# A change to a kernel

A Trainium2 kernel in Tile for eight cores. Each change is traced through the code before it is run; then its result is given, and at the end why.

## The inputs

From the reference program:

~~~python
kernel_name = 'mk_seq_preln_d1_jaxref_r8_38cda3'
_drawn_inputs = setup_float32
def setup_float32(seed: int=0):
    np.random.seed(seed)
    _w = jnp.asarray
    def _L0_attn_setup():
        import jax, jax.numpy as jnp
        import numpy as np
        HEADS, D_MODEL, D_V = (16, 128, 64)
        D_K = D_MODEL // HEADS
        key = jax.random.key(0)
        k1, k2, k3, k4, k5 = jax.random.split(key, 5)
        B, T = (2, 256)
        s = 1.0 / np.sqrt(D_MODEL)
        return {'x': jax.random.normal(k1, (B, T, D_MODEL), dtype=jnp.float32), 'Wq': jax.random.normal(k2, (D_MODEL, HEADS * D_K), dtype=jnp.float32) * s, 'Wk': jax.random.normal(k3, (D_MODEL, HEADS * D_K), dtype=jnp.float32) * s, 'Wv': jax.random.normal(k4, (D_MODEL, HEADS * D_V), dtype=jnp.float32) * s, 'Wo': jax.random.normal(k5, (HEADS * D_V, D_MODEL), dtype=jnp.float32) * (1.0 / np.sqrt(HEADS * D_V))}
    _L0_attn_in = _L0_attn_setup()
    def _L0_ffn_setup():
        import jax, jax.numpy as jnp
        import numpy as np
        NUM_EXPERTS = 8
        EXPERT_CAPACITY = 2.0
        key = jax.random.key(0)
        k1, k2, k3, k4 = jax.random.split(key, 4)
        B, T, C, H, E = (4, 512, 128, 512, NUM_EXPERTS)
        x = jax.random.normal(k1, (B, T, C), jnp.float32)
        gate_w = jax.random.normal(k2, (C, E), jnp.float32) * 0.02
        w1 = jax.random.normal(k3, (E, C, H), jnp.float32) * 0.02
        w2 = jax.random.normal(k4, (E, H, C), jnp.float32) * 0.02
        return {'x': x, 'gate_w': gate_w, 'w1': w1, 'w2': w2}
    _L0_ffn_in = _L0_ffn_setup()
    _d = {'L0_attn_x': _L0_attn_in['x'], 'L0_attn_Wq': _L0_attn_in['Wq'], 'L0_attn_Wk': _L0_attn_in['Wk'], 'L0_attn_Wv': _L0_attn_in['Wv'], 'L0_attn_Wo': _L0_attn_in['Wo'], 'L0_ffn_gate_w': _L0_ffn_in['gate_w'], 'L0_ffn_w1': _L0_ffn_in['w1'], 'L0_ffn_w2': _L0_ffn_in['w2']}
    _x0 = _d['L0_attn_x']
    _d['L0_attn_x'] = jax.random.normal(jax.random.fold_in(jax.random.key(0), 1), (16, 256, 128), dtype=_x0.dtype)
    del _x0
    return _d
def setup_float32(seed=0):
    import zlib
    import numpy as np
    out = dict(_drawn_inputs(seed))
    spreads = {}
    factors = {'L0_ffn_gate_w': 5.358, 'L0_ffn_w1': 4.79, 'L0_ffn_w2': 4.711}
    for name, (base, spread) in spreads.items():
        noise = np.random.default_rng([zlib.crc32(name.encode()), seed]).standard_normal(out[name].shape)
        drawn = base * np.exp(spread * noise) if base else spread * noise
        out[name] = jnp.asarray(drawn.astype(out[name].dtype))
    for name, factor in factors.items():
        out[name] = (out[name] * factor).astype(out[name].dtype)
    return out
def setup_inputs():
    return {k: jnp.asarray(v).astype(jnp.bfloat16) for k, v in setup_float32(0).items()}
~~~

## The kernel

This version passes the check below. Parts that the changes do not touch are left out, as marked.

~~~python
import numpy as np
import ml_dtypes
import concourse.bass as bass
from concourse import mybir
F32 = mybir.dt.float32
BF = mybir.dt.bfloat16
I32 = mybir.dt.int32
ALU = mybir.AluOpType
ACT = mybir.ActivationFunctionType
AX = mybir.AxisListType
PSUM = bass.MemoryType.PSUM
D = 128
H = 16
DV = 64
# ... lines 15 to 21 stand in the diff
    i = np.arange(128)
    ident = np.eye(128, dtype=np.float32)
    slot = np.arange(CAP)
    iota = np.stack([slot, slot, 2 * slot - 255, 2 * slot - 255], axis=1).reshape(1, 4 * CAP)
    iota = np.broadcast_to(iota, (128, 4 * CAP)).astype(np.float32)
    mean = np.full((128, 128), 1.0 / 128, np.float32)
    cb = np.concatenate([ident, mean, iota], axis=1).astype(ml_dtypes.bfloat16)
    qm = np.stack([((i // 8) % 4 == j) for j in range(4)], axis=1).astype(np.float32)
    eps = np.full((128, 1), 1e-5, np.float32)
    tie = np.stack([255 - 2 * i, 254 - 2 * i], axis=1).astype(np.int32)
    tie = np.repeat(tie[:, :, None], E, axis=2).reshape(128, 16).view(np.float32)
    hsum = ((i[:, None] // 8) == np.arange(H)[None, :]).astype(np.float32)
    cf = np.concatenate([qm, eps, tie, hsum, ident], axis=1).astype(np.float32)
    return nc.inline_tensor(np.ascontiguousarray(cb), name="cb"), nc.inline_tensor(np.ascontiguousarray(cf), name="cf")
def kernel(tc, ins, outs):
    nc = tc.nc
    x = ins["L0_attn_x"]
    out = outs[0]
    cb_d, cf_d = _consts(nc)
    V, A, G, T, S_ = nc.vector, nc.scalar, nc.gpsimd, nc.tensor, nc.sync
    with (
        tc.tile_pool(name="w", bufs=1) as wp,
        tc.tile_pool(name="pt", bufs=6) as ptp,
        tc.tile_pool(name="s", bufs=2) as sp,
        tc.tile_pool(name="ct", bufs=5) as ctp,
        tc.tile_pool(name="htp", bufs=5) as htp,
        tc.tile_pool(name="sl", bufs=1) as slp,
        tc.tile_pool(name="cx", bufs=2, space=PSUM) as pcx,
        tc.tile_pool(name="yy", bufs=1, space=PSUM) as py,
        tc.tile_pool(name="ms", bufs=1, space=PSUM) as pms,
    ):
        sc_cm = tc.tile_pool(name="sc", bufs=2, space=PSUM, reuse_waits="tile")
        psc = sc_cm.__enter__()
        def bank(pool, shape, dt, name):
            t = pool.tile([128, 2048 // (2 if dt == BF else 4)], dt, name=name)
            n = int(np.prod(shape[1:]))
            v = t[0 : shape[0], 0:n]
            if len(shape) == 3:
                v = v.rearrange("p (a b) -> p a b", b=shape[2])
            elif len(shape) == 4:
                v = v.rearrange("p (a b c) -> p a b c", b=shape[2], c=shape[3])
            return v
        A.preload_act_table_set("natural_log_exp_and_others")
        x_sb = wp.tile([128, 4, D], BF, name="x_sb")
        xp = wp.tile([128, 4, D], BF, name="xp")
        cb = wp.tile([128, 512], BF, name="cb")
        cf = wp.tile([128, 37], F32, name="cf")
        wq = wp.tile([128, 128], BF, name="wq")
        wk = wp.tile([128, 128], BF, name="wk")
        wv = wp.tile([128, H * DV], BF, name="wv")
        wo = wp.tile([128, 4, 2, D], BF, name="wo")
        gw = wp.tile([128, E], BF, name="gw")
# ... lines 74 to 77 left out
        A.dma_start(out=cf[:], in_=cf_d[:, 0:37])
        G.dma_start(out=cb[:, 0:128], in_=cb_d[:, 0:128])
# ... lines 80 to 96 left out
        eps = cf[:, 4:5]
        hsum = cf[:, 21:37]
        tie = cf[:, 5:21].rearrange("p (a e) -> p a e", e=E)
        identf_t = wp.tile([128, 128], F32, name="identf")
        S_.dma_start(out=identf_t[:], in_=cf_d[:, 37:165])
        identf = identf_t[:]
        def stats(src, tag):
            st = sp.tile([128, 2, 6], F32, name="st" + tag)
            mv = sp.tile([128, 2, 2], F32, name="mv" + tag)
            lv = sp.tile([128, 2], F32, name="lv" + tag)
            rs = sp.tile([128, 2], F32, name="rs" + tag)
# ... lines 108 to 120 left out
        zz = wp.tile([128, 512], BF, name="zz")
        V.memset(zz[:], 0.0)
        dum = wp.tile([128, 1], F32, name="dum")
        neg = wp.tile([128, 1], F32, name="neg")
        V.memset(neg[:], -1.0)
        kq = wp.tile([128, 2, 2, 256], BF, name="kq")
        xres = wp.tile([128, 4, D], F32, name="xres")
        qm = wp.tile([128, 4, 512], BF, name="qm")
        v = wp.tile([128, 4, H, DV + 1], BF, name="v")
        x2 = wp.tile([128, 4, D], F32, name="x2")
        G.memset(v[:, :, :, DV : DV + 1], 1.0)
        xnT = [None, None]
        def warm(n):
            dm = psc.tile([128, 2, 512], F32, name="sc")[:, 0, :]
# ... lines 135 to 141 left out
            xnb[b] = sp.tile([128, 2, D], BF, name="xn")
            apply(xnb[b], lambda i: x_sb[:, 2 * b + i, :], *lnst[b])
        def ln_transpose(b, pool, name):
            tp = bank(pool, [128, 2, 128], BF, name)
# ... lines 146 to 153 left out
        def q_mask(b, j, src, eng=None):
# ... lines 155 to 169 left out
        def scores(b, j, half):
            sc = psc.tile([128, 2, 512], F32, name="sc")
            t0 = b * 256
            for u in range(2):
                g = half * 2 + u
                rows = slice(32 * g, 32 * g + 32)
                T.matmul(sc[:, u, 128:384], lhsT=kq[rows, b, 0, 0:128], rhs=qm[rows, j, t0 : t0 + 256], start=True, stop=True)
                T.matmul(sc[:, u, 0:128], lhsT=kq[rows, b, 0, 128:256], rhs=qm[rows, j, t0 + 128 : t0 + 256], start=True, stop=True)
            return sc
        def probs(sc):
            pt = ptp.tile([128, 2, 384], BF, name="pt")
            A.activation(pt[:], sc[:, :, 0:384], ACT.Exp, scale=8.0 ** -0.5)
            dg = pt[:, :, 0:256].rearrange("p a (k q) -> p a k q", q=128)
            G.affine_select(
                out=dg, in_=dg, pattern=[[0, 2], [0, 2], [1, 128]], compare_op=ALU.is_ge, fill=0.0, base=0, channel_multiplier=-1,
            )
            return pt
        def ctx_mm(b, j, pts, pool=None, nm="cx", guard=None):
            cxs = []
            for q in range(2):
                raw = (pool or pcx).tile([128, 512], F32, name=nm)
                cx = raw[:, 0 : 4 * (DV + 1)].rearrange("p (a b) -> p a b", b=DV + 1)
                if guard is not None and q == 0:
                    T.matmul(raw[0:1, 320 : 320 + H], lhsT=guard[:], rhs=hsum, start=True, stop=True)
                    T.matmul(raw[:, 344 : 344 + E], lhsT=mean, rhs=gw[:], start=True, stop=True)
                    cxs.append((raw[0:1, 320 : 320 + H], raw[:, 344 : 344 + E]))
                for g in range(4):
                    h = 4 * g + j
                    pt, u = pts[g // 2], g % 2
                    if q == 0:
                        T.matmul(cx[:, g, :], lhsT=pt[:, u, 128:256], rhs=v[:, 2 * b, h, :], start=True, stop=True)
                    else:
                        T.matmul(cx[:, g, :], lhsT=pt[:, u, 256:384], rhs=v[:, 2 * b, h, :], start=True, stop=False)
                        T.matmul(cx[:, g, :], lhsT=pt[:, u, 0:128], rhs=v[:, 2 * b + 1, h, :], start=False, stop=True)
                cxs.append(cx)
            return cxs
        def norm(cxs):
            cn = sp.tile([128, 2, 4, DV], BF, name="cn")
            rd = sp.tile([128, 2, 4], F32, name="rd")
            for q in range(2):
                V.reciprocal(rd[:, q], cxs[q][:, :, DV])
            for q in range(2):
                V.tensor_tensor(out=cn[:, q], in0=cxs[q][:, :, 0:DV], in1=rd[:, q].unsqueeze(2).to_broadcast([128, 4, DV]), op=ALU.mult)
            return cn
        def ctx_tr(cn):
            tp = bank(pms, [128, 2, 256], BF, "ms")
            for q in range(2):
                for pr in range(2):
                    T.transpose(tp[:, pr, 128 * q : 128 * q + 128], cn[:, q, 2 * pr : 2 * pr + 2, :].rearrange("p a d -> p (a d)"), ident)
            return tp
        def ct_ev(tp, eng=None):
            ct = ctp.tile([128, 2, 256], BF, name="ct")
            (A.copy if eng is A else V.tensor_copy)(ct[:], tp)
            return ct
        def wo_mm(y, j, ct):
            for q in range(2):
                for pr in range(2):
                    T.matmul(
# ... lines 228 to 290 stand in the diff
            for w in range(2):
                e = 4 * qd + 2 * u + w
# ... lines 293 to 321 stand in the diff
                in0=iota.unsqueeze(1).to_broadcast([128, 2, CAP, 4]),
                in1=st["vb", qd][:].unsqueeze(2).to_broadcast([128, 2, CAP, 4]), op=ALU.is_equal,
            )
        def gather(st, qd, pool, nm):
            xb = pool.tile([128, 512], F32, name=nm)
# ... lines 327 to 343 stand in the diff
                for i in range(2):
                    for u in range(2):
                        T.transpose(tp[64 * u : 64 * u + 64, c, 128 * i : 128 * i + 128], st["S"][:, qd, i, :, 2 * c + u], ident)
            st["tp", qd] = tp
        def s_ev(st, qd, eng):
            evac(eng, st["spt"][:, 2 * qd : 2 * qd + 2, :], st["tp", qd])
        def h_mm(st, qd, half, dst):
            for w in range(2):
# ... lines 352 to 364 stand in the diff
                    T.matmul(op[:, i, :], lhsT=st["spt"][:, c, 128 * i : 128 * i + 128], rhs=st["ys"][:, c, :], start=(c == 0 and i == 0), stop=(c == 3), skip_group_check=True)
        def o_add(b, op, eng=None):
            (eng or V).tensor_tensor(out=o_sb[b][:], in0=op.rearrange("p a c -> p (a c)"), in1=x2[:, 2 * b : 2 * b + 2, :].rearrange("p a c -> p (a c)"), op=ALU.add)
        SAFE = 60.0
        safe_bits = int(np.float32(SAFE * 8.0 ** 0.5).view(np.int32))
        absm = wp.tile([128, 2, 2], F32, name="absm")
        def guard_max(b):
            V.tensor_reduce(out=absm[:, b, :], in_=kq[:, b], axis=AX.X, op=ALU.max, apply_absolute_value=True)
        def guard_prod():
            mx = wp.tile([128, 2], F32, name="gmx")
            V.tensor_tensor(out=mx[:], in0=absm[:, 0, :], in1=absm[:, 1, :], op=ALU.max)
            pr = wp.tile([128, 1], F32, name="gpr")
            V.tensor_tensor(out=pr[:], in0=mx[:, 0:1], in1=mx[:, 1:2], op=ALU.mult)
            return pr
        def slow_attention():
            sl = lambda shape, dt, name: slp.tile(shape, dt, name=name)
            cm = sl([128, 2, 256], F32, "scm")
            G.memset(cm[:], 0.0)
            for qb in range(2):
                G.affine_select(out=cm[:, qb, :], in_=cm[:, qb, :], pattern=[[-1, 256]], compare_op=ALU.is_ge, fill=-3e38, base=qb, channel_multiplier=2)
            wos = sl([64, H, D], BF, "swos")
            S_.dma_start(out=wos[:], in_=ins["L0_attn_Wo"].rearrange("(h d) c -> d h c", d=DV))
            with tc.For_i(0, 2, 1) as b, tc.For_i(0, 2, 1) as qb, tc.For_i(0, H, 1) as h:
                qh = sl([128, 128], BF, "sqh")
                kk = sl([128, 256], BF, "skk")
                vh = sl([128, 2, DV], BF, "svh")
                wh = sl([64, D], BF, "swh")
                V.tensor_tensor(out=qh[:], in0=kq[:].rearrange("p b w (t k) -> p b w k t", k=2)[:, bass.ds(b, 1), 1, bass.ds(qb, 1), :].rearrange("p a o t -> p (a o t)"), in1=hsum[:, bass.ds(h, 1)].to_broadcast([128, 128]), op=ALU.mult)
                V.tensor_copy(kk[:], kq[:, bass.ds(b, 1), 0, :].rearrange("p a t -> p (a t)"))
                V.tensor_copy(vh[:], v[:, bass.ds(2 * b, 2), bass.ds(h, 1), 0:DV].rearrange("p a o d -> p a (o d)"))
                V.tensor_copy(wh[:], wos[:, bass.ds(h, 1), :].rearrange("p a c -> p (a c)"))
                sps = bank(pcx, [128, 256], F32, "cx")
                T.matmul(sps, lhsT=qh[:], rhs=kk[:], start=True, stop=True)
                ss = sl([128, 256], F32, "ss")
                V.scalar_tensor_tensor(out=ss[:], in0=sps, scalar=8.0 ** -0.5, in1=cm[:, bass.ds(qb, 1), :].rearrange("p a t -> p (a t)"), op0=ALU.mult, op1=ALU.add)
                nm = sl([128, 1], F32, "snm")
                V.tensor_reduce(out=nm[:], in_=ss[:], axis=AX.X, op=ALU.max, negate=True)
                den = sl([128, 1], F32, "sden")
                A.activation(ss[:], ss[:], ACT.Exp, bias=nm[:], accum_out=den[:])
                rd = sl([128, 1], F32, "srd")
                V.reciprocal(rd[:], den[:])
                pn = sl([128, 256], BF, "spn")
                V.tensor_scalar(out=pn[:], in0=ss[:], scalar1=rd[:], scalar2=None, op0=ALU.mult)
                tp = bank(pms, [128, 2, 128], BF, "ms")
                for k in range(2):
                    T.transpose(tp[:, k, :], pn[:, 128 * k : 128 * k + 128], ident)
                pT = sl([128, 2, 128], BF, "spT")
                V.tensor_copy(pT[:], tp)
                cps = bank(pcx, [DV, 128], F32, "cx")
                for k in range(2):
                    T.matmul(cps, lhsT=vh[:, k, :], rhs=pT[:, k, :], start=(k == 0), stop=(k == 1))
# ... lines 416 to 421 left out
        def run(g, n=99):
            for _ in range(n):
                if next(g, 1) == 1:
                    return
        ALLE = {mybir.EngineType.PE, mybir.EngineType.Activation, mybir.EngineType.DVE, mybir.EngineType.Pool}
        states = [{}, {}]
        gwc = wp.tile([128, E], F32, name="gwc")
        with tc.manual_schedule(engines=ALLE), nc.allow_low_precision(reason="integer counts of at most 256 are exact in bf16"):
# ... lines 430 to 438 left out
            v00 = v_mm(0, 0, py, "yy")
            v01 = v_mm(0, 1, pms, "ms")
# ... lines 441 to 446 left out
            seq = [(b, j, h) for b in range(2) for j in range(4) for h in range(2)]
            sc = [scores(*seq[0]), scores(*seq[1])]
            v11 = v_mm(1, 1, pcx, "cx")
            v10 = v_mm(1, 0, py, "yy")
            pt = {}
# ... lines 452 to 464 left out
            cts = {}
            x2v = lambda b: x2[:, 2 * b : 2 * b + 2, :]
# ... lines 467 to 470 left out
            def more(k):
                if k < 16:
                    sc.append(scores(*seq[k]))
            dm = bank(pcx, [128, 512], F32, "cx")
            for _ in range(1):
                T.matmul(dm, lhsT=zz[:, 0:128], rhs=zz[:], start=True, stop=True)
            cn = None
            FILL = 2
            XV = {0: (2, 0), 1: (2, 1), 2: (3, 0), 3: (3, 1)}
            def wo_step(J):
                wo_mm(y, J % 4, cts[J])
                if 0 < J < 3:
                    for _ in range(FILL):
                        T.matmul(ybank[:, 256:512], lhsT=zz[:, 0:128], rhs=zz[:, 0:256], start=False, stop=False, skip_group_check=True)
            for J in range(4):
                more(2 * J + 4)
                tp = ctx_tr(cn) if J else None
                cxs = ctx_mm(0, J, [pt[2 * J], pt[2 * J + 1]], guard=gpr if J == 2 else None)
                if J == 2:
                    gsum, mp = cxs.pop(0)
                if J:
                    cts[J - 1] = ct_ev(tp)
                pt[2 * J + 3] = probs(sc.pop(0))
                if J == 0:
                    kqp = bank(py, [128, 2, 256], F32, "yy")
                    for i, w in enumerate((wk, wq)):
                        T.matmul(kqp[:, i, :], lhsT=w[:], rhs=xnT[1][:].rearrange("p a b -> p (a b)"), start=True, stop=True)
                vps = v_mm(*XV[J], pms, "ms")
                if J == 1:
                    ybank = py.tile([128, 512], F32, name="yy")
                    y = ybank[:, 0:256].rearrange("p (a c) -> p a c", c=D)
                if J:
                    wo_step(J - 1)
                more(2 * J + 5)
                pt[2 * J + 4] = probs(sc.pop(0))
                if J == 0:
                    A.copy(kq[:, 1], kqp)
                v_ev(*XV[J], vps, A)
                if J in (2, 3):
                    for k in (2 * J - 4, 2 * J - 3):
                        G.tensor_copy(xres[:, k, :], xp[:, k, :])
                if J in (0, 1):
                    q_mask(1, 2 * J, kq[:, 1, 1, :], G)
                    q_mask(1, 2 * J + 1, kq[:, 1, 1, :], G)
                cn = norm(cxs)
                if J == 0:
                    guard_max(0)
                if J == 1:
                    guard_max(1)
                    gpr = guard_prod()
                if J == 2:
                    fl = wp.tile([1, 1], F32, name="gfl")
                    V.tensor_reduce(out=fl[:], in_=gsum, axis=AX.X, op=ALU.max)
                    V.tensor_tensor(out=gwc[:], in0=gw[:], in1=mp, op=ALU.subtract)
            pt[11] = probs(sc.pop(0))
            bad = nc.values_load(fl[:].bitcast(I32), min_val=0, max_val=2 ** 31 - 1)
            with tc.If(bad > safe_bits, preferred_fallthrough_block=True):
                slow_attention()
                V.memset(v[:, :, :, 0:DV], 0.0)
                V.memset(kq[:], 0.0)
                V.memset(qm[:], 0.0)
                for k in (8, 9, 10, 11):
# ... lines 533 to 675 stand in the diff
            for b in range(2):
                cc.remote_dma_broadcast_einops(every[b][:], o_sb[b][:], remote_sem=cc.sems[b], repeat="R p f -> S p R f")
            for b in range(2):
                cc.wait_inc(cc.sems[b], 16, acquire=[every[b][:]])
                nc.sync.dma_start(out=ov[b], in_=every[b][:])
~~~

## The check

Each version is built for the chip and then run in the instruction-level simulator with its race detector on. The run must end, and the outputs must be finite and agree with the reference within bounds. A version can fail by a data race, a semaphore race, a deadlock, NaN or inf, wrong values, a read of memory that it has not written, or a refusal by the build. The simulator fills memory that was never written with NaN and refuses most reads of bytes that still belong to an earlier tile. Tile gives a tile its slot at its first write; tiles of one tag take their slots in the order in which the code first writes them, while other ready work may be reordered; a deadlock over slots is found when the kernel is built. The race detector takes semaphore waits and drains, with what follows from them, as order. Queue order serves between TensorE's matmuls and transposes, except in the row-tile case below; on another engine it does not order a compute instruction's write after an earlier compute instruction's read, whatever the distance. It also counts as data races, when nothing orders them, two engines on one PSUM bank and 32-partition quadrant, reads included; two matmuls from different row tiles of one tiling mode into one bank and quadrant; and two Pool instructions in which different Q7 cores both read or both write the same 16 partitions, the cores being counted from each operand's start partition. A wait on an engine's compute instruction covers its earlier compute instructions. Most reads of SBUF or PSUM bytes last written under another tensor's name are refused, padding included.

## Change 1, to the kernel above

~~~diff
--- before.py
+++ after.py
@@ -15,7 +15,17 @@
 E = 8
 HID = 512
 CAP = 64
-ACT_E = (2, 3, 6, 7)
+ON_ACT = ()
+ON_DVE = ()
+ORDER = (
+    "tr3 S12 ct3 ctx4 e12 S13 na4 wo3 e13 nb4 S14 sel12 x20 ctx5 e14 sel13 bn0 tr4 T0 nb5 S15 xT0 sel14 ct4 lv0 e15 gate0 na5 xc0 mx0 rs0 ctx6 "
+    "sel15 sb0 tr5 na6 xn0 wo4 ex0 ct5 nb6 wo5 sm0 ctx7 rr0 p0 tr6 key0 na7 pb0 kb000 nk0 ct6 kb001 nb7 cV002 wo6 cA003 tr7 cV001 kb011 cA001 ct7 "
+    "cA000 cV000 wo7 cV003 cA011 x21 cA012 kb010 bn1 cA010 T1 cA002 cV010 xc1 lv1 cV013 xT1 oh00 rs1 cA013 gate1 xn1 cV011 cV012 gat00 mx1 oh01 "
+    "str00 xi00 sb1 gat01 sev00 ex1 h001 tbl sm1 h000 rr1 p1 str01 key1 pb1 nk1 kb100 sev01 xi01 ge001 cV102 cV100 ge000 kb101 cV101 kb110 cV103 "
+    "cA100 y000 cA101 cV112 cA102 kb111 cV113 cV111 cA103 y001 cV110 cA111 h011 oh10 cA113 h010 ye00 gat10 ge010 cb00 ge011 y010 xi10 y011 cA112 "
+    "cA110 str10 ye01 h100 oh11 cb01 sev10 ge100 h101 oa0 gat11 ge101 y100 xi11 y101 h110 ye10 h111 ge110 str11 ge111 y110 sev11 y111 cb10 ye11 "
+    "cb11 oa1 "
+).split()
 def input_shard_spec():
     return {"L0_attn_x": (("core_a", "core_b", "hbm"), None, None)}
 def _consts(nc):
@@ -228,63 +238,6 @@
                         y[:, q, :], lhsT=ct[:, pr, q : q + 255 : 2], rhs=wo[:, j, pr, :],
                         start=(j == 0 and pr == 0 and q == 0), stop=(j == 3 and pr == 1), skip_group_check=True,
                     )
-        def chain(b, st, pool, pname):
-            x2b = lambda i: x2[:, 2 * b + i, :]
-            sb = lambda shape, dt, name: sp.tile(shape, dt, name=name)
-            xn2 = sb([128, 2, D], BF, "xn2")
-            bst, mv, lv, rs = sb([128, 2, 6], F32, "st2"), sb([128, 2, 2], F32, "mv2"), sb([128, 2], F32, "lv2"), sb([128, 2], F32, "rs2")
-            tp = bank(pool, [128, 2, 128], F32, pname)
-            for i in range(2):
-                T.transpose(tp[:, i, :], x2b(i), identf)
-            x2T = sb([128, 2, 128], F32, "x2T")
-            yield
-            for i in range(2):
-                V.bn_stats(out=bst[:, i, :], in_=x2b(i))
-            for i in range(2):
-                V.bn_aggr(out=mv[:, i, :], in_=bst[:, i, :])
-            A.copy(x2T[:], tp)
-            yield
-            gp = bank(pool, [128, 2, E], F32, pname)
-            for i in range(2):
-                T.matmul(gp[:, i, :], lhsT=x2T[:, i, :], rhs=gwc[:], start=True, stop=True)
-            A.activation(lv[:], mv[:, :, 1], ACT.Ln, bias=eps)
-            A.activation(rs[:], lv[:], ACT.Exp, scale=-0.5)
-            yield
-            mx = sb([128, 2], F32, "mx")
-            V.tensor_reduce(out=mx[:], in_=gp, axis=AX.X, op=ALU.max)
-            yield
-            ex = sb([128, 2, E], F32, "ex")
-            for i in range(2):
-                V.tensor_scalar(out=ex[:, i, :], in0=gp[:, i, :], scalar1=mx[:, i : i + 1], scalar2=rs[:, i : i + 1], op0=ALU.subtract, op1=ALU.mult)
-            A.activation(ex[:], ex[:], ACT.Exp)
-            st["last"] = ex
-            yield
-            sm = sb([128, 2], F32, "sm")
-            V.tensor_reduce(out=sm[:], in_=ex[:], axis=AX.X, op=ALU.add)
-            rsm = sb([128, 2], F32, "rsm")
-            V.reciprocal(rsm[:], sm[:])
-            yield
-            p = sb([128, 2, E], F32, "p")
-            V.scalar_tensor_tensor(
-                out=p[:], in0=ex[:], scalar=1e-30, in1=rsm[:].unsqueeze(2).to_broadcast([128, 2, E]), op0=ALU.max, op1=ALU.mult
-            )
-            yield
-            key = sb([128, 2, E], F32, "key")
-            V.scalar_tensor_tensor(
-                out=key[:].bitcast(I32), in0=p[:].bitcast(I32), scalar=-256, in1=tie.bitcast(I32), op0=ALU.bitwise_and, op1=ALU.bitwise_or
-            )
-            yield
-            nkey = sb([128, 2, E], F32, "nkey")
-            G.tensor_tensor(out=nkey[:], in0=key[:], in1=neg[:].to_broadcast([128, 2 * E]).rearrange("p (a e) -> p a e", e=E), op=ALU.mult)
-            st.update(key=key, nkey=nkey)
-            yield
-            pb = sb([128, 2, E], BF, "pb")
-            G.tensor_copy(pb[:], p[:])
-            st.update(xn2=xn2, pb=pb)
-            xc = sb([128, 2, D], F32, "xc")
-            G.tensor_tensor(out=xc[:], in0=x2[:, 2 * b : 2 * b + 2, :], in1=mv[:, :, 0:1].to_broadcast([128, 2, D]), op=ALU.subtract)
-            G.tensor_tensor(out=xn2[:], in0=xc[:], in1=rs[:].unsqueeze(2).to_broadcast([128, 2, D]), op=ALU.mult)
-            yield
         o_sb = [wp.tile([128, 2 * D], BF, name=f"o_sb{b}") for b in range(2)]
         def kb_mm(st, qd, u, pool=None, nm="pk"):
             kb = bank(pool or pk, [128, 2, 256], F32, nm)
@@ -293,29 +246,6 @@
                 for i in range(2):
                     T.transpose(kb[:, w, 128 * i : 128 * i + 128], st["key"][:, i, e : e + 1].to_broadcast([128, 128]), identf)
             st["kb", qd, u] = kb
-            if u == 1:
-                return
-            st["vb", qd] = sp.tile([128, 2, 4], BF, name="vb")
-            if "S" not in st:
-                st["S"] = sp.tile([128, 2, 2, CAP, 4], BF, name="S")
-                st["xin"] = sp.tile([128, E, CAP], BF, name="xin")
-                st["spt"] = sp.tile([128, 4, 256], BF, name="spt")
-                st["ys"] = sp.tile([128, 4, D], BF, name="ys")
-                st["ps"] = sp.tile([128, 4], F32, name="ps")
-        def countV(st, qd):
-            for i in range(2):
-                for w in range(2):
-                    e = 4 * qd + w
-                    jk = sp.tile([128, 256], BF, name="jkv")
-                    V.tensor_scalar(out=jk[:], in0=st["kb", qd, 0][:, w, :], scalar1=st["key"][:, i, e : e + 1], scalar2=0.0, op0=ALU.is_gt, op1=ALU.add, accum_out=st["vb", qd][:, i, w : w + 1])
-                    yield
-        def countA(st, qd):
-            for i in range(2):
-                for w in range(2):
-                    e = 4 * qd + 2 + w
-                    jk = sp.tile([128, 256], BF, name="jka")
-                    A.activation(jk[:], st["kb", qd, 1][:, w, :], ACT.Sign, bias=st["nkey"][:, i, e : e + 1], accum_out=st["vb", qd][:, i, 2 + w : 3 + w])
-                    yield
         def onehot(st, qd):
             V.tensor_tensor(
                 out=st["S"][:, qd],
@@ -327,17 +257,12 @@
             S = st["S"]
             for i in range(2):
                 T.matmul(xb[:, 0:256], lhsT=st["xn2"][:, i, :], rhs=S[:, qd, i].rearrange("p s e -> p (s e)"), start=(i == 0), stop=(i == 1))
-            for w in range(4):
-                e, u = 4 * qd + w, w % 2
-                for i in range(2):
-                    T.matmul(xb[64 * u : 64 * u + 64, 256 + w // 2 : 257 + w // 2], lhsT=S[:, qd, i, :, w], rhs=st["pb"][:, i, e : e + 1], start=(i == 0), stop=(i == 1))
             st["xb", qd] = xb
         def evac(eng, dst, src):
             (A.copy if eng is A else V.tensor_copy)(dst, src)
         def xin_ev(st, qd, eng):
             xb = st["xb", qd]
             evac(eng, st["xin"][:, 4 * qd : 4 * qd + 4, :], xb[:, 0:256].rearrange("p (s e) -> p e s", e=4))
-            evac(eng, st["ps"][:, 2 * qd : 2 * qd + 2], xb[:, 256:258])
         def s_tr(st, qd, pool, nm):
             tp = bank(pool, [128, 2, 256], BF, nm)
             for c in range(2):
@@ -352,13 +277,18 @@
                 e = 4 * qd + 2 * half + w
                 for hc in range(4):
                     T.matmul(dst[:, w, hc, :], lhsT=w1[:, e, hc * 128 : (hc + 1) * 128], rhs=st["xin"][:, e, :], start=True, stop=True)
+        def ps_mm(st, qd, ps):
+            for w in range(4):
+                e, u = 4 * qd + w, w % 2
+                for i in range(2):
+                    T.matmul(ps[64 * u : 64 * u + 64, w // 2 : 1 + w // 2], lhsT=st["S"][:, qd, i, :, w], rhs=st["pb"][:, i, e : e + 1], start=(i == 0), stop=(i == 1))
         def y_mm(st, qd, half, ht, yp):
             for k in range(4):
                 for u in range(2):
                     e = 4 * qd + 2 * half + u
                     T.matmul(yp[64 * u : 64 * u + 64, half, :], lhsT=ht[:, u, k, :], rhs=w2[:, e, k, :], start=(k == 0), stop=(k == 3))
-        def y_ev(st, qd, yp, eng=None):
-            (eng or V).tensor_tensor(out=st["ys"][:, 2 * qd : 2 * qd + 2, :], in0=yp, in1=st["ps"][:, 2 * qd : 2 * qd + 2].unsqueeze(2).to_broadcast([128, 2, D]), op=ALU.mult)
+        def y_ev(st, qd, yp, ps):
+            V.tensor_tensor(out=st["ys"][:, 2 * qd : 2 * qd + 2, :], in0=yp, in1=ps.unsqueeze(2).to_broadcast([128, 2, D]), op=ALU.mult)
         def combine(st, qd, op):
             for c in (2 * qd, 2 * qd + 1):
                 for i in range(2):
@@ -533,143 +463,197 @@
                     V.memset(pt[k][:], 1.0)
                 V.memset(cn[:], 0.0)
                 V.memset(y, 0.0)
-            s0, s1 = states
-            more(12)
-            tp = ctx_tr(cn)
-            cxs = ctx_mm(1, 0, [pt[8], pt[9]])
-            more(13)
-            cts[3] = ct_ev(tp)
-            wo_step(3)
-            pt[12] = probs(sc.pop(0))
-            pt[13] = probs(sc.pop(0))
-            cn = norm(cxs)
-            more(14)
-            tp = ctx_tr(cn)
-            V.tensor_tensor(out=x2v(0), in0=y, in1=xres[:, 0:2, :], op=ALU.add)
-            cxs = ctx_mm(1, 1, [pt[10], pt[11]])
-            cts[4] = ct_ev(tp)
-            c0 = chain(0, s0, py, "yy")
-            more(15)
-            run(c0, 1)
-            pt[14] = probs(sc.pop(0))
-            cn = norm(cxs)
-            run(c0, 1)
-            pt[15] = probs(sc.pop(0))
-            tp = ctx_tr(cn)
-            cxs = ctx_mm(1, 2, [pt[12], pt[13]])
-            run(c0, 1)
-            cts[5] = ct_ev(tp)
-            cn = norm(cxs)
-            run(c0, 2)
-            sc_cm.__exit__(None, None, None)
-            pk_cm = tc.tile_pool(name="pk", bufs=4, space=PSUM, reuse_waits="tile")
-            pk = pk_cm.__enter__()
-            def dummy(t, n, w=512):
-                for _ in range(n):
-                    T.matmul(t[:, 0:w], lhsT=zz[:, 0:128], rhs=zz[:, 0:w], start=True, stop=True)
-            tp = ctx_tr(cn)
-            cts[6] = ct_ev(tp)
-            run(c0, 3)
-            cx7 = ctx_mm(1, 3, [pt[14], pt[15]])
-            cn = norm(cx7)
-            y = bank(py, [128, 2, D], F32, "yy")
-            for jj in range(3):
-                wo_mm(y, jj, cts[4 + jj])
-            run(c0)
-            kb_mm(s0, 0, 0)
-            v00, v01 = countV(s0, 0), countV(s0, 1)
-            tp = ctx_tr(cn)
-            cts[7] = ct_ev(tp)
-            kb_mm(s0, 0, 1)
-            a00, a01 = countA(s0, 0), countA(s0, 1)
-            run(a00)
-            run(v00, 2)
-            wo_mm(y, 3, cts[7])
-            V.tensor_tensor(out=x2v(1), in0=y, in1=xres[:, 2:4, :], op=ALU.add)
-            kb_mm(s0, 1, 0)
-            c1 = chain(1, s1, py, "yy")
-            run(c1, 2)
-            kb_mm(s0, 1, 1)
-            run(v00)
-            run(c1, 1)
-            run(a01, 1)
-            run(c1, 2)
-            onehot(s0, 0)
-            gather(s0, 0, pcx, "cx")
-            s_tr(s0, 0, pms, "ms")
-            run(v01, 1)
-            A.activation(dum[:], s1["last"][:, 0, 0:1], ACT.Gelu)
-            run(c1, 4)
-            kb_mm(s1, 0, 0)
-            kb_mm(s1, 0, 1)
-            run(c1)
-            run(v01)
-            run(a01)
-            xin_ev(s0, 0, A)
-            s_ev(s0, 0, V)
-            v10, v11 = countV(s1, 0), countV(s1, 1)
-            a10, a11 = countA(s1, 0), countA(s1, 1)
-            kb_mm(s1, 1, 0)
-            kb_mm(s1, 1, 1)
-            onehot(s0, 1)
-            run(v10)
-            run(a10)
-            gather(s0, 1, pcx, "cx")
-            s_tr(s0, 1, pms, "ms")
-            xin_ev(s0, 1, V)
-            s_ev(s0, 1, V)
-            run(a11)
-            onehot(s1, 0)
-            run(v11)
-            onehot(s1, 1)
-            hts = {}
-            def h_half(st, b, qd, hf):
-                hp = bank(pk, [128, 2, 4, CAP], F32, "pk")
-                h_mm(st, qd, hf, hp)
-                ht = htp.tile([128, 2, 4, CAP], BF, name="ht")
-                A.activation(ht[:], hp, ACT.Gelu)
-                hts[b, qd, hf] = ht
-            h_half(s0, 0, 0, 0)
-            h_half(s0, 0, 0, 1)
-            gather(s1, 0, pcx, "cx")
-            xin_ev(s1, 0, V)
-            h_half(s0, 0, 1, 0)
-            h_half(s0, 0, 1, 1)
-            gather(s1, 1, pcx, "cx")
-            xin_ev(s1, 1, V)
-            yp = bank(py, [128, 2, D], F32, "yy")
-            y_mm(s0, 0, 0, hts[0, 0, 0], yp)
-            y_mm(s0, 0, 1, hts[0, 0, 1], yp)
-            y_ev(s0, 0, yp)
-            s_tr(s1, 0, pms, "ms")
-            s_ev(s1, 0, V)
-            h_half(s1, 1, 0, 0)
-            h_half(s1, 1, 0, 1)
-            yp = bank(py, [128, 2, D], F32, "yy")
-            y_mm(s0, 1, 0, hts[0, 1, 0], yp)
-            y_mm(s0, 1, 1, hts[0, 1, 1], yp)
-            y_ev(s0, 1, yp)
-            s_tr(s1, 1, pms, "ms")
-            s_ev(s1, 1, V)
-            h_half(s1, 1, 1, 0)
-            h_half(s1, 1, 1, 1)
-            op0 = bank(pms, [128, 2, D], F32, "ms")
-            combine(s0, 0, op0)
-            combine(s0, 1, op0)
-            o_add(0, op0)
-            yp1 = bank(py, [128, 2, D], F32, "yy")
-            y_mm(s1, 0, 0, hts[1, 0, 0], yp1)
-            y_mm(s1, 0, 1, hts[1, 0, 1], yp1)
-            y_ev(s1, 0, yp1)
-            op1 = bank(pcx, [128, 2, D], F32, "cx")
-            yp2 = bank(pcx, [128, 2, D], F32, "cx")
-            y_mm(s1, 1, 0, hts[1, 1, 0], yp2)
-            y_mm(s1, 1, 1, hts[1, 1, 1], yp2)
-            combine(s1, 0, op1)
-            y_ev(s1, 1, yp2)
-            combine(s1, 1, op1)
-            o_add(1, op1)
-        pk_cm.__exit__(None, None, None)
+            F = {}
+            C = {}
+            pk_box = []
+            def pk_pool():
+                if not pk_box:
+                    sc_cm.__exit__(None, None, None)
+                    cm = tc.tile_pool(name="pk", bufs=3, space=PSUM, reuse_waits="tile")
+                    pk_box.extend([cm, cm.__enter__()])
+                    dcm = tc.tile_pool(name="dm", bufs=1, space=PSUM, reuse_waits="tile")
+                    pk_box.extend([dcm, dcm.__enter__()])
+                    C["dm"] = pk_box[3].tile([128, 512], F32, name="dm")
+                return pk_box[1]
+            def reg(name, f, *a):
+                F[name] = lambda: f(*a)
+            def f_S(k):
+                C["sc", k] = scores(*seq[k])
+            C["sc", 12 - 1] = None
+            def f_e(k):
+                t = ptp.tile([128, 2, 384], BF, name="pt")
+                A.activation(t[:], C["sc", k][:, :, 0:384], ACT.Exp, scale=8.0 ** -0.5)
+                pt[k] = t
+            def f_sel(k):
+                dg = pt[k][:, :, 0:256].rearrange("p a (k q) -> p a k q", q=128)
+                G.affine_select(out=dg, in_=dg, pattern=[[0, 2], [0, 2], [1, 128]], compare_op=ALU.is_ge, fill=0.0, base=0, channel_multiplier=-1)
+            def f_ctx(J):
+                C["cx", J] = ctx_mm(1, J - 4, [pt[2 * J], pt[2 * J + 1]])
+            def f_n(J, q):
+                if ("cn", J) not in C:
+                    C["cn", J] = sp.tile([128, 2, 4, DV], BF, name="cn")
+                    C["rd", J] = sp.tile([128, 2, 4], F32, name="rd")
+                c, rd = C["cn", J], C["rd", J]
+                V.reciprocal(rd[:, q], C["cx", J][q][:, :, DV])
+                V.tensor_tensor(out=c[:, q], in0=C["cx", J][q][:, :, 0:DV], in1=rd[:, q].unsqueeze(2).to_broadcast([128, 4, DV]), op=ALU.mult)
+            def f_tr(J):
+                C["tp", J] = ctx_tr(C["cn", J])
+            def f_ct(J, eng):
+                cts[J] = ct_ev(C["tp", J], eng)
+            def f_wo(J):
+                if J == 3:
+                    wo_step(3)
+                    return
+                if J == 4:
+                    C["y1"] = bank(py, [128, 2, D], F32, "yy")
+                wo_mm(C["y1"], J - 4, cts[J])
+            def f_x2(b):
+                V.tensor_tensor(out=x2v(b), in0=C["y1"] if b else y, in1=xres[:, 2 * b : 2 * b + 2, :], op=ALU.add)
+            C["cn", 3] = cn
+            for k in range(12, 16):
+                reg(f"S{k}", f_S, k)
+                reg(f"e{k}", f_e, k)
+                reg(f"sel{k}", f_sel, k)
+            for J in range(3, 8):
+                reg(f"ctx{J}", f_ctx, J)
+                reg(f"na{J}", f_n, J, 0)
+                reg(f"nb{J}", f_n, J, 1)
+                reg(f"tr{J}", f_tr, J)
+                reg(f"ct{J}", f_ct, J, A if f"ct{J}" in ON_ACT else V)
+                reg(f"wo{J}", f_wo, J)
+            sb = lambda shape, dt, name: sp.tile(shape, dt, name=name)
+            def chain_ops(b):
+                st = states[b]
+                x2b = lambda i: x2[:, 2 * b + i, :]
+                def f_T():
+                    st["xtp"] = bank(py, [128, 2, 128], F32, "yy")
+                    for i in range(2):
+                        T.transpose(st["xtp"][:, i, :], x2b(i), identf)
+                def f_bn():
+                    bst, st["mv"] = sb([128, 2, 6], F32, "st2"), sb([128, 2, 2], F32, "mv2")
+                    for i in range(2):
+                        V.bn_stats(out=bst[:, i, :], in_=x2b(i))
+                    for i in range(2):
+                        V.bn_aggr(out=st["mv"][:, i, :], in_=bst[:, i, :])
+                def f_xT():
+                    st["x2T"] = sb([128, 2, 128], F32, "x2T")
+                    A.copy(st["x2T"][:], st["xtp"])
+                def f_gate():
+                    st["gp"] = bank(py, [128, 2, E], F32, "yy")
+                    for i in range(2):
+                        T.matmul(st["gp"][:, i, :], lhsT=st["x2T"][:, i, :], rhs=gwc[:], start=True, stop=True)
+                def f_lv():
+                    st["lv"] = sb([128, 2], F32, "lv2")
+                    A.activation(st["lv"][:], st["mv"][:, :, 1], ACT.Ln, bias=eps)
+                def f_rs():
+                    st["rs"] = sb([128, 2], F32, "rs2")
+                    A.activation(st["rs"][:], st["lv"][:], ACT.Exp, scale=-0.5)
+                def f_mx():
+                    st["mx"] = sb([128, 2], F32, "mx")
+                    V.tensor_reduce(out=st["mx"][:], in_=st["gp"], axis=AX.X, op=ALU.max)
+                def f_sb():
+                    st["ex"] = sb([128, 2, E], F32, "ex")
+                    for i in range(2):
+                        V.tensor_scalar(out=st["ex"][:, i, :], in0=st["gp"][:, i, :], scalar1=st["mx"][:, i : i + 1], scalar2=st["rs"][:, i : i + 1], op0=ALU.subtract, op1=ALU.mult)
+                def f_ex():
+                    A.activation(st["ex"][:], st["ex"][:], ACT.Exp)
+                def f_sm():
+                    st["sm"] = sb([128, 2], F32, "sm")
+                    V.tensor_reduce(out=st["sm"][:], in_=st["ex"][:], axis=AX.X, op=ALU.add)
+                def f_rr():
+                    st["rsm"] = sb([128, 2], F32, "rsm")
+                    V.reciprocal(st["rsm"][:], st["sm"][:])
+                def f_p():
+                    st["p"] = sb([128, 2, E], F32, "p")
+                    V.scalar_tensor_tensor(
+                        out=st["p"][:], in0=st["ex"][:], scalar=1e-30, in1=st["rsm"][:].unsqueeze(2).to_broadcast([128, 2, E]), op0=ALU.max, op1=ALU.mult
+                    )
+                def f_key():
+                    st["key"] = sb([128, 2, E], F32, "key")
+                    V.scalar_tensor_tensor(
+                        out=st["key"][:].bitcast(I32), in0=st["p"][:].bitcast(I32), scalar=-256, in1=tie.bitcast(I32), op0=ALU.bitwise_and, op1=ALU.bitwise_or
+                    )
+                def f_nk():
+                    st["nkey"] = sb([128, 2, E], F32, "nkey")
+                    G.tensor_tensor(out=st["nkey"][:], in0=st["key"][:], in1=neg[:].to_broadcast([128, 2 * E]).rearrange("p (a e) -> p a e", e=E), op=ALU.mult)
+                def f_pb():
+                    st["pb"] = sb([128, 2, E], BF, "pb")
+                    G.tensor_copy(st["pb"][:], st["p"][:])
+                def f_xc():
+                    st["xc"] = sb([128, 2, D], F32, "xc")
+                    G.tensor_tensor(out=st["xc"][:], in0=x2v(b), in1=st["mv"][:, :, 0:1].to_broadcast([128, 2, D]), op=ALU.subtract)
+                def f_xn():
+                    st["xn2"] = sb([128, 2, D], BF, "xn2")
+                    G.tensor_tensor(out=st["xn2"][:], in0=st["xc"][:], in1=st["rs"][:].unsqueeze(2).to_broadcast([128, 2, D]), op=ALU.mult)
+                for nm, f in dict(T=f_T, bn=f_bn, xT=f_xT, gate=f_gate, lv=f_lv, rs=f_rs, mx=f_mx, sb=f_sb, ex=f_ex, sm=f_sm, rr=f_rr, p=f_p, key=f_key, nk=f_nk, pb=f_pb, xc=f_xc, xn=f_xn).items():
+                    reg(f"{nm}{b}", f)
+                reg(f"x2{b}", f_x2, b)
+            def expert_ops(b, q):
+                st = states[b]
+                def f_kb(u):
+                    kb_mm(st, q, u, pk_pool())
+                def vb():
+                    if ("vb", q) not in st:
+                        st["vb", q] = sp.tile([128, 2, 4], BF, name="vb")
+                    return st["vb", q]
+                def f_cV(n):
+                    i, w = n // 2, n % 2
+                    e = 4 * q + w
+                    jk = sp.tile([128, 256], BF, name="jkv")
+                    V.tensor_scalar(out=jk[:], in0=st["kb", q, 0][:, w, :], scalar1=st["key"][:, i, e : e + 1], scalar2=0.0, op0=ALU.is_gt, op1=ALU.add, accum_out=vb()[:, i, w : w + 1])
+                def f_cA(n):
+                    i, w = n // 2, n % 2
+                    e = 4 * q + 2 + w
+                    jk = sp.tile([128, 256], BF, name="jka")
+                    A.activation(jk[:], st["kb", q, 1][:, w, :], ACT.Sign, bias=st["nkey"][:, i, e : e + 1], accum_out=vb()[:, i, 2 + w : 3 + w])
+                def f_h(f):
+                    st["h", q, f] = bank(pk_pool(), [128, 2, 4, CAP], F32, "pk")
+                    h_mm(st, q, f, st["h", q, f])
+                def f_ge(f):
+                    st["ht", q, f] = htp.tile([128, 2, 4, CAP], BF, name="ht")
+                    A.activation(st["ht", q, f][:], st["h", q, f], ACT.Gelu)
+                def f_y(f):
+                    if ("yp", q) not in st:
+                        st["yp", q] = py.tile([128, 512], F32, name="yy")
+                        ps_mm(st, q, st["yp", q][:, 256:258])
+                    y_mm(st, q, f, st["ht", q, f], st["yp", q][:, 0:256].rearrange("p (a c) -> p a c", c=D))
+                def f_ye():
+                    y_ev(st, q, st["yp", q][:, 0:256].rearrange("p (a c) -> p a c", c=D), st["yp", q][:, 256:258])
+                def f_cb():
+                    if "op" not in st:
+                        st["op"] = bank(pcx, [128, 2, D], F32, "cx")
+                    combine(st, q, st["op"])
+                for u in range(2):
+                    reg(f"kb{b}{q}{u}", f_kb, u)
+                    reg(f"h{b}{q}{u}", f_h, u)
+                    reg(f"ge{b}{q}{u}", f_ge, u)
+                    reg(f"y{b}{q}{u}", f_y, u)
+                for n in range(4):
+                    reg(f"cV{b}{q}{n}", f_cV, n)
+                    reg(f"cA{b}{q}{n}", f_cA, n)
+                reg(f"oh{b}{q}", onehot, st, q)
+                reg(f"gat{b}{q}", gather, st, q, pcx, "cx")
+                reg(f"xi{b}{q}", xin_ev, st, q, V if f"xi{b}{q}" in ON_DVE else A)
+                reg(f"str{b}{q}", s_tr, st, q, pms, "ms")
+                reg(f"sev{b}{q}", s_ev, st, q, A if f"sev{b}{q}" in ON_ACT else V)
+                reg(f"ye{b}{q}", f_ye)
+                reg(f"cb{b}{q}", f_cb)
+            for b in range(2):
+                chain_ops(b)
+                for q in range(2):
+                    expert_ops(b, q)
+                st = states[b]
+                st["S"] = sp.tile([128, 2, 2, CAP, 4], BF, name="S")
+                st["xin"] = sp.tile([128, E, CAP], BF, name="xin")
+                st["spt"] = sp.tile([128, 4, 256], BF, name="spt")
+                st["ys"] = sp.tile([128, 4, D], BF, name="ys")
+                reg(f"oa{b}", lambda b=b: o_add(b, states[b]["op"]))
+            reg("tbl", lambda: A.activation(dum[:], states[1]["ex"][:, 0, 0:1], ACT.Gelu))
+            reg("dm", lambda: T.matmul(C["dm"][:], lhsT=zz[:, 0:128], rhs=zz[:], start=True, stop=True))
+            for name in ORDER:
+                F[name]()
+        pk_box[2].__exit__(None, None, None)
+        pk_box[0].__exit__(None, None, None)
         every = [wp.tile([128, 8, 2 * D], BF, name=f"every{b}") for b in range(2)]
         ov = out.rearrange("(r b) (p k) c -> b p r (k c)", b=2, p=128)
         with tc.collective(replica_groups=[list(range(8))], shared_outs=[every[0][:], every[1][:]], sems=2) as cc:
~~~

### Trace

1. The diff, in order.
 - Header: `ACT_E` goes; `ON_ACT`, `ON_DVE` (both empty) and the `ORDER` list of step names arrive.
 - `chain` (a generator using pool tags yy, xn2, st2, mv2, ex, p, key, nkey, pb, xc) is removed.
 - `kb_mm` loses its tail, which allocated vb, S, xin, spt, ys and ps. `countV` and `countA` go.
 - `gather` loses the eight matmuls into `xb[..., 256:258]`. `xin_ev` loses the copy of those two columns into SBUF `ps`.
 - New `ps_mm` writes the same products to a `ps` argument. `y_ev` takes `ps` as an argument.
 - The main schedule becomes closures in `F`, run by `for name in ORDER`. pk goes from 4 to 3 banks and a one-bank dm pool is added.

2. PSUM space. cx 2 + yy 1 + ms 1 + sc 2×2 = 8 banks. After `sc_cm.__exit__`: 2 + 1 + 1 + pk 3 + dm 1 = 8, so it fits. `pk_pool()` is first called by `kb000`, which stands after `e15`, the last reader of an sc tile. `dm` is registered but absent from `ORDER`, so that tile is never written or read.

3. Is any pk slot wanted before its readers have been issued? First writes run kb000, kb001, kb011, kb010, h001, h000, kb100, kb101, kb110, kb111, h011, h010, h100, h101, h110, h111.
 - The fourth, kb010, needs kb000's readers: cV002, cV001, cV000 and cV003 all stand before it.
 - h001 needs cA003, cA001, cA000, cA002: all earlier.
 - Middle: kb111 needs kb100's cV102, cV100, cV101, cV103: earlier. h010 needs kb110's cV112, cV113, cV111, cV110: earlier.
 - Last: h111 needs h100's `ge100`: earlier. No cycle over pk.

4. yy, one slot. y, read by x20; T0, read by xT0; gate0, read by mx0 and sb0; wo4 opens `y1` after sb0, and x21 reads it after wo7; then T1/xT1 and gate1/mx1/sb1. The y000 tile is read by ye00 before y010; ye01 stands before y100, and ye10 before y110. Each release precedes the next first write.

5. cx, two slots. ctx5 follows na4 and nb4. ctx6 follows nb5 and na5, whose swapped order is harmless because `if ("cn", J) not in C` creates the tile in whichever comes first. ctx7 follows na6 and nb6. gat00 and gat01 follow nb7; gat10 follows xi00; op0 at cb00 follows xi01; gat11 follows xi10; cb10 follows oa0. ms alternates tr/ct and str/sev, each pair closed before the next. Both tags close.

6. ht has five: ge101 is sixth and reuses ge000's tile, read by y000 earlier; ge111 reuses ge010's, read by y010. S, xin, spt and ys have two slots for two states, with state 0 written first.

7. Producers before consumers. lv0 follows bn0; sb0 follows mx0 and rs0; key0 precedes kb000; nk0 precedes cA003; oh00 follows all eight counts for (0,0), cV003 and cA002 included. `tbl` reads `states[1]["ex"]` after ex1. `kb_mm` still has `pool or pk`, but the caller always passes `pk_pool()`, so the unbound `pk` is not evaluated. Whether `ACT_E` is used in an omitted line cannot be seen.

8. `ps_mm` shares a bank with `y_mm`. Does a `start=True` of one destroy the other? `ps_mm` runs each two-matmul group to its end: columns 256 and 257, partitions 64u to 64u+63, K = 128. `y_mm` then starts groups at columns 0 to 255. A start clears written bits of the bank and quadrants, not data, as the Trainium skill's PSUM page states; the finished ps columns keep their values. No two groups are open at once, and K = 128 leaves no separate row tiles. Its inputs S and pb are ready: oh00 and pb0 precede y000; oh11 and pb1 precede y110. The writes are sound.

9. Now the reader. `f_ye` calls `y_ev(st, q, st["yp", q][:, 0:256]..., st["yp", q][:, 256:258])`. `y_ev` issues `V.tensor_tensor(out=st["ys"]..., in0=yp, in1=ps.unsqueeze(2).to_broadcast([128, 2, D]), op=ALU.mult)`. `st["yp", q]` is `py.tile([128, 512], F32, name="yy")`, and py has `space=PSUM`. So in0 and in1 both lie in PSUM. Before, in1 was `st["ps"]`, an SBUF tile filled by the removed `evac(eng, st["ps"]..., xb[:, 256:258])`.

10. Is that operand legal? The PSUM page says a VectorE instruction may take at most one tensor input from PSUM; given two, the chip reads the second as zeros and raises nothing. Pointer scalars are exempt, yet `in1` here is a [128, 2, 128] broadcast tensor operand of `tensor_tensor`, not a scalar. The exemption does not apply.

11. Do other VectorE instructions here mix memories the same way? `norm` and `f_n` use PSUM with SBUF `rd`; `f_x2` PSUM with SBUF xres; `o_add` PSUM with SBUF x2; `gwc` SBUF with PSUM mp. Each has one PSUM tensor. `f_sb` and `f_cV` take scalars from SBUF. Only `y_ev` breaks the rule, in all four calls ye00, ye01, ye10, ye11.

12. Consequence. If the build checks operands against the hardware rule, it refuses at this instruction. If it lets it through and the zeros are modelled, every ys becomes 0, `combine` adds nothing, and the output is x2 alone: finite and wrong. The Trainium skill does not say whether a build check exists for this rule.

13. Weighing. Slot rotation, bank ordering and producer order close for every tag traced. The certain fault is the two-PSUM-input `tensor_tensor` in `y_ev`, met on every schedule. A build for the chip meets it before any value is computed, so refusal is the first expected failure; wrong values from a zeroed second input is the alternative.

Verdict before the run: the build refuses it (chance of passing: 8 in 100).

### Result

The version was refused by the build.

~~~text
AssertionError: tensor_tensor: in0 and in1 cannot both be in PSUM; an instruction reads at most one non-scalar input from PSUM (copy one to SBUF first)
~~~

## Trying a fix

Steps 9 and 10 found this fault: the refused `tensor_tensor` is `y_ev`'s multiply, where `in0=yp` and `in1=ps` are slices of one `yy` bank. A repair can put the two `ps` columns in SBUF first; doing so inside `y_ev` covers all four calls.

~~~diff
--- before.py
+++ after.py
@@ -289,5 +289,7 @@
                     T.matmul(yp[64 * u : 64 * u + 64, half, :], lhsT=ht[:, u, k, :], rhs=w2[:, e, k, :], start=(k == 0), stop=(k == 3))
         def y_ev(st, qd, yp, ps):
-            V.tensor_tensor(out=st["ys"][:, 2 * qd : 2 * qd + 2, :], in0=yp, in1=ps.unsqueeze(2).to_broadcast([128, 2, D]), op=ALU.mult)
+            pss = sp.tile([128, 2], F32, name="pss")
+            V.tensor_copy(pss[:], ps)
+            V.tensor_tensor(out=st["ys"][:, 2 * qd : 2 * qd + 2, :], in0=yp, in1=pss[:].unsqueeze(2).to_broadcast([128, 2, D]), op=ALU.mult)
         def combine(st, qd, op):
             for c in (2 * qd, 2 * qd + 1):
~~~

The multiply then has one PSUM input, `yp`, and one SBUF input, `pss`. The new tag takes two slots of 8 bytes per partition, and each tile is read directly after its write, so four uses close. No PSUM bank is added, and `ps_mm` still precedes the copy. The remaining risk is a fault in the long `ORDER` list that the refusal hid, such as the unused `dm` tile, but the slot orders recount cleanly. Chance of passing: 85 in 100.

The patched version passed the check.

The run confirms the build and simulation; the patched version was not run on a chip. The patch cures the fault: each multiply now has one PSUM tensor. It gives up the change's removal of the SBUF copy of the gate sums, adding one `V.tensor_copy` per `ye` step, but `ps_mm` and `ORDER` stay. The copy could also stand in `f_ye`. Leaving the `dm` tile unused did no harm. The 8 bytes per partition named before the run are the data of one `pss` tile; Tile pads its slot to 32 bytes per partition.

## Why change 1 failed

The deciding rule is that a VectorE instruction takes at most one tensor input from PSUM. It stands in the Trainium skill's PSUM page, which exempts pointer scalars, and the builder asserts it. Before the change the evacuation in `xin_ev`, `evac(eng, st["ps"][:, 2 * qd : 2 * qd + 2], xb[:, 256:258])`, protected the multiply by keeping the gate sums in SBUF. The build stops, so no program reaches a chip.

The trace in hindsight. The forecast was right. Steps 9 and 10 decided it: both operands of `y_ev` were traced to one PSUM tile, and the pointer-scalar exemption was tested and rejected because `in1` is a broadcast tensor. One sentence of step 8 is false: "No two groups are open at once". `y_mm` loops `k` outside `u`, so its groups for `u` 0 and 1 are open together; they lie on partitions 0 to 63 and 64 to 127, which are different quadrants, so neither start clears the other's bits and the step's conclusion stands.

Step 12 left open whether the build checks this rule; the message settles that it does. Step 7 left `ACT_E` in omitted lines unresolved; the patched version changes only `y_ev`, so no use of that name stopped its build or run. It also keeps the pool rotations of the existing tags and the `ps_mm` groups in the `yy` bank, which agrees with steps 3 to 7 and with the conclusion of step 8. No second fault showed.

To carry over. When a change drops a PSUM-to-SBUF copy and feeds the PSUM slice straight to a VectorE instruction, check the memory of every tensor input: only one may be in PSUM, while a [P, 1] pointer scalar does not count.
